# Graph network forward pass: edge convolution, neighbour-mean layers and row normalisation

A Trainium2 kernel in raw Bass, and a series of changes to it. Each change is traced through the code, then its result is given.

The kernel cuts the edges into `CHUNKS` chunks of 512 and the nodes into `UNITS` units of 1024 rows. Each engine runs its own queue of stages (among them `edge1`, `edge2`, `edge3`, `dense`, `edge5`, `edge6`), and `steps` unrolls the first and last trips around a `Fori` over pairs, so that `p` picks one of two buffer slots. The gpsimd queue gathers and scatters rows through indices staged in `idx_stage`; the sync queue loads and stores dense rows; the tensor, scalar and vector queues do products, activations, statistics and running sums. Buffers such as `xb`, `ob`, `rl` and `tr` are reused from stage to stage. Counted semaphores such as `b_y`, `l_x` and `l_bst` order writes against the reads before them.

## The inputs

The reference program's inputs, by name, type and shape:

~~~text
x: float32 [100000, 128]
src: int32 [25000]
dst: int32 [25000]
L0_gnn_theta_w: float32 [128, 128]
L0_gnn_phi_w: float32 [128, 128]
L0_gnn_fc1_w: float32 [128, 128]
L0_gnn_bn0_g: float32 [128]
L0_gnn_bn0_b: float32 [128]
L0_gnn_bn1_g: float32 [128]
L0_gnn_bn1_b: float32 [128]
L1_gnn_W1l: float32 [128, 128]
L1_gnn_b1l: float32 [128]
L1_gnn_W1r: float32 [128, 128]
L1_gnn_W2l: float32 [128, 128]
L1_gnn_b2l: float32 [128]
L1_gnn_W2r: float32 [128, 128]
~~~

## The kernel

This version passes the check below. Parts that the changes do not touch are left out, as marked.

~~~python
import concourse.bass as bass
from concourse import mybir
from contextlib import ExitStack
def gnn_program(nc, x, src, dst, theta_w, phi_w, fc1_w, bn0_g, bn0_b, bn1_g, bn1_b,
                w1l, b1, w1r, w2l, b2, w2r, out):
    f32, i32, bf16, u8 = mybir.dt.float32, mybir.dt.int32, mybir.dt.bfloat16, mybir.dt.uint8
    ALU, ACT, AX = mybir.AluOpType, mybir.ActivationFunctionType, mybir.AxisListType
    P = 128
    N, C = x.shape
    E = src.shape[0]
    EPS = 1e-5
    T = 4
    CH = T * P
    CHUNKS = -(-E // CH)
    EP = CHUNKS * CH
    TILES = EP // P
    LASTN = E - (CHUNKS - 1) * CH
    B = 2
    Q = TILES // B
    G = 8
    UN = G * P
    UNITS = -(-N // UN)
    HALF = UN // 2
    Z = P
    PZ = 80
    assert E % P and CHUNKS % 2 == 1 and TILES == B * Q and Q <= P and N % PZ == 0 and UNITS == 2 * CHUNKS
    def scratch(name, shape, dt):
        return nc.dram_tensor(name, shape, dt, kind="Internal").ap()
# ... lines 29 to 38 left out
    with ctx:
        def sb(name, shape, dt=f32):
            return ctx.enter_context(nc.sbuf_tensor(name, shape, dt))
        def pb(name, shape):
            return ctx.enter_context(nc.psum_tensor(name, shape, f32))
        def sem(name):
            return ctx.enter_context(nc.semaphore(name))
        def sems(name):
            return [sem(f"{name}{k}") for k in range(2)]
# ... lines 48 to 83 left out
        dT = sb("dT", [P, 2, CH])
        bnE = sb("bnE", [P, CHUNKS, 6])
        mvE = sb("mvE", [P, 8])
        rl = sb("rl", [P, 2, CH])
        sc = sb("sc", [P, 2, CH])
        tr = sb("tr", [P, 2, CH])
        PA = pb("PA", [P, UN])
        PC = pb("PC", [P, UN])
        PE_ = [pb(f"PE{k}", [P, CH]) for k in range(4)]
        def ge(e, s, v):
            if not (isinstance(v, int) and v <= 0):
                e.wait_ge(s, v)
        def wait_apart(e, s, v):
            e.wait_ge(s, v)
            e.sem_inc(s_apart, 1)
        def steps(e, first, last, body, head=2, tail=0):
            i = first
            while i < last and (i < first + head or i % 2):
                body(i, i // 2, i % 2)
                i += 1
            stop = max(i // 2, (last - tail) // 2)
            if stop > i // 2:
                with e.Fori(i // 2, stop) as j:
                    body(j * 2, j, 0)
                    body(j * 2 + 1, j, 1)
            for i in range(2 * stop if stop > i // 2 else i, last):
                body(i, i // 2, i % 2)
        def half(t, h):
            return t[:, h * HALF:(h + 1) * HALF]
        def tiles(ap, n):
            return ap.rearrange("p (t c) -> p t c", t=n)
        def cols(i):
            return bass.ds(i * CH, CH)
        s_apart = sem("waited")
        s_par, s_tlay, s_w = sem("params_loaded"), sem("targets_loaded"), sem("weights_loaded")
        s_pad, s_pads = sem("pad_tiles_set"), sem("padded_rows_written")
        s_zero, s_same, s_sameb = sem("tables_zeroed"), sem("same_row_written"), sem("same_loaded")
        s_id, s_cst = sem("identity_built"), sem("constants_set")
        s_row, s_dv, s_rowT, s_carry, s_carryT = (sem(n) for n in (
            "row_ready", "dve_setup", "row_transposed", "carry_ready", "carry_transposed"))
# ... lines 124 to 129 left out
        b_sq, b_red, b_std2, b_r2, b_out = (sem(n) for n in ("squares_ready", "squares_summed", "std2_ready", "rstd2_ready", "unit_out"))
        p_idx = sem("indices_staged")
        e_g, e_sp = sems("x_rows_gathered"), sems("x_rows_spilled")
        e_dd, e_T, e_ev, e_mm, e_c, e_bn = (sem(n) for n in (
            "difference_ready", "rows_transposed", "columns_ready", "edge_product", "edge_copied", "edge_stats"))
        m_st, m_aff = sem("norm_std"), sem("norm_affine")
        f_r, f_mm, f_c = sem("relu0_ready"), sem("fc1_done"), sem("fc1_copied")
        q_set, q_get = sems("positions_set"), sems("positions_got")
        q_max = sem("positions_masked")
        k_r, k_sc, k_T, k_m = sem("relu1_ready"), sem("sum0_ready"), sem("sum0_transposed"), sem("mean0_ready")
        k_st = sems("mean0_stored")
# ... lines 141 to 143 left out
        l_T, l_ev, l_sc, l_t, l_tu, l_h, l_hr, l_w2, l_b = (sem("l_" + n) for n in (
            "y_transposed", "y_columns", "sum1_ready", "sum1_projected", "t1_ready", "h_product", "h_ready", "w2_done", "base2_ready"))
        l_tst, l_bst = sems("t1_stored"), sems("base2_stored")
        o_g, o_b, o_st = sems("t1_gathered"), sems("base2_loaded"), sems("rows_scattered")
        o_h, o_r, o_sc, o_a, o_m, o_z, o_sq, o_red, o_std, o_rs, o_out = (sem("o_" + n) for n in (
            "h_product", "h_ready", "sum2_ready", "sum2_projected", "mean2_ready", "z_ready", "squares_ready",
            "squares_summed", "std_ready", "rstd_ready", "out_ready"))
        RL = 7
        rl_i = sq[:, :]
        def lay_i(k):
            return tiles(ob[:, k // 2, (k % 2) * HALF:(k % 2) * HALF + B * P].bitcast(i32), B)[0:Q]
        def lay(k):
            t = (xb[:, 0], xb[:, 1], yb, yT, hT)[k // 4] if k >= 8 else xb[:, k // 4]
            return tiles(t[:, (k % 4) * B * P:(k % 4) * B * P + B * P], B)[0:Q]
        START, S_, EIDX, SCAN, CNT, INV, ENDF, DM, DSC, XDI, SRCF, ONE = range(12)
        SAME8 = tiles(dT[:, 0, 0:B * P // 4].bitcast(u8), B)[0:Q]
# ... lines 160 to 164 left out
        def unit_rows(t, u):
            at = N - UN if isinstance(u, int) and u == UNITS - 1 else u * UN
            return t[bass.ds(at, UN), :].rearrange("(p g) c -> p (g c)", p=P)
        def chunk_rows(tab, i):
            return tab[bass.ds(i * CH + Z, CH), :].rearrange("(t p) c -> p t c", p=P)
        @block.sync
        def _(sp):
            for k, w in enumerate((theta_w, phi_w, fc1_w, w1l, w1r, w2l, w2r)):
                sp.dma_start(w_in[:, k, :], w).then_inc(s_w, 16)
            sp.wait_ge(s_pad, 1)
            sp.dma_start(dst_pad[bass.ds(1, E)], dst).then_inc(s_pads, 16)
            sp.dma_start(src_pad[bass.ds(0, E)], src).then_inc(s_pads, 16)
            sp.dma_start(dst_pad[bass.ds(0, 1)].rearrange("(a n) -> a n", a=1), idx_stage[0:1, 0, 0:1]).then_inc(s_pads, 16)
            sp.dma_start(dst_pad[bass.ds(1 + E, EP + 1 - E)].rearrange("(a n) -> a n", a=1),
                         pos_idx[0:1, 0:EP + 1 - E]).then_inc(s_pads, 16)
            sp.dma_start(src_pad[bass.ds(E, EP - E)].rearrange("(a n) -> a n", a=1),
                         row_of[0:1, 0:EP - E]).then_inc(s_pads, 16)
            sp.wait_ge(s_pads, 80)
            for k in range(3):
                sp.dma_start(lay_i(k), dst_pad[bass.ds(k, EP)].rearrange("(b q n) -> q b n", b=B, q=Q)).then_inc(s_tlay, 16)
            sp.dma_start(lay_i(3), src_pad.rearrange("(b q n) -> q b n", b=B, q=Q)).then_inc(s_tlay, 16)
            for k, v in enumerate((bn0_g, bn0_b, bn1_g, bn1_b, b1)):
# ... lines 187 to 192 left out
            sp.dma_start(position.rearrange("(p n) a -> p (n a)", p=PZ),
                         edge_cols[0:PZ, 0:N // PZ].bitcast(i32)).then_inc(s_zero, 16)
            sp.dma_start(mean0_tab[0:Z, :], edge_cols[:, 0:C]).then_inc(s_zero, 16)
            sp.dma_start(t1_tab[0:Z, :], edge_cols[:, 0:C]).then_inc(s_zero, 16)
            sp.wait_ge(s_idx, 1)
            def load_unit(u, j, p):
                ge(sp, b_y, u - 1)
                sp.dma_start(xb[:, p, :], unit_rows(x, u)).then_inc(b_x[p], 16)
            def store_unit(u, j, p):
                ge(sp, b_out, u + 1)
                if isinstance(u, int) and u == UNITS - 1:
                    sp.wait_ge(b_st[1 - p], 16 * (j + 1))
                sp.dma_start(unit_rows(out, u), ob[:, p, :]).then_inc(b_st[p], 16)
            def edge1(i, j, p):
                load_unit(i, j, p)
                sp.wait_ge(e_g[p], 128 * (j + 1))
                sp.dma_start(xs_spill[i] if isinstance(i, int) else xs_spill[bass.ds(i, 1)].rearrange("a p n -> (a p) n"),
                             g1[:, p, 0:CH]).then_inc(e_sp[p], 16)
                sp.dma_start(xd_spill[i] if isinstance(i, int) else xd_spill[bass.ds(i, 1)].rearrange("a p n -> (a p) n"),
                             g1[:, p, CH:2 * CH]).then_inc(e_sp[p], 16)
                if isinstance(i, int) and i == 0:
                    return
                store_unit(i - 1, *((i - 1) // 2, 1 - p) if isinstance(i, int) else (j - 1 + p, 1 - p))
            steps(sp, 0, CHUNKS, edge1)
            def store_mean0(i, j, p):
                sp.wait_ge(k_m, i + 1)
                sp.dma_start(chunk_rows(mean0_tab, i), tiles(tr[:, p, :], T)).then_inc(k_st[p], 16)
            steps(sp, 0, CHUNKS, store_mean0)
            def dense(u, j, p):
                load_unit(u, j, p)
                store_unit(u - 1, *((u - 1) // 2, 1 - p) if isinstance(u, int) else (j - 1 + p, 1 - p))
            steps(sp, CHUNKS, UNITS, dense, tail=2)
            store_unit(UNITS - 1, (UNITS - 1) // 2, (UNITS - 1) % 2)
            sp.wait_ge(k_st[0], 16 * ((CHUNKS + 1) // 2))
            sp.wait_ge(k_st[1], 16 * (CHUNKS // 2))
            sp.wait_ge(e_sp[0], 32 * ((CHUNKS + 1) // 2))
            sp.wait_ge(e_sp[1], 32 * (CHUNKS // 2))
            sp.wait_ge(b_y, UNITS)
            def at(t, i):
                return t[i] if isinstance(i, int) else t[bass.ds(i, 1)].rearrange("a p n -> (a p) n")
            def load5(i, j, p):
                ge(sp, l_x, i - 1)
                sp.dma_start(xb[:, p, 0:CH], at(xs_spill, i)).then_inc(l_ld[p], 16)
                sp.dma_start(xb[:, p, CH:2 * CH], at(xd_spill, i)).then_inc(l_ld[p], 16)
                sp.dma_start(tiles(ob[:, p, CH:2 * CH], T), chunk_rows(mean0_tab, i)).then_inc(l_ld[p], 16)
            def store5(i, j, p):
                sp.wait_ge(l_tu, i + 1)
                sp.dma_start(chunk_rows(t1_tab, i), tiles(tr[:, p, :], T)).then_inc(l_tst[p], 16)
                sp.wait_ge(l_b, i + 1)
                sp.dma_start(at(base2, i), rl[:, p, :]).then_inc(l_bst[p], 16)
            def edge5(i, j, p):
                load5(i, j, p)
                if not (isinstance(i, int) and i == 0):
                    store5(i - 1, *((i - 1) // 2, 1 - p) if isinstance(i, int) else (j - 1 + p, 1 - p))
            steps(sp, 0, CHUNKS, edge5)
            store5(CHUNKS - 1, (CHUNKS - 1) // 2, (CHUNKS - 1) % 2)
            sp.wait_ge(l_bst[0], 16 * ((CHUNKS + 1) // 2))
            sp.wait_ge(l_bst[1], 16 * (CHUNKS // 2))
            sp.wait_ge(l_y, CHUNKS)
            def load6(i, j, p):
                ge(sp, o_z, i - 1)
                sp.dma_start(xb[:, p, 0:CH], at(base2, i)).then_inc(o_b[p], 16)
            steps(sp, 0, CHUNKS, load6)
        @block.gpsimd
        def _(gp):
            gp.memset(ident[:, :], 0.0).then_inc(s_id, 1)
            gp.wait_ge(s_id, 1)
# ... lines 260 to 268 left out
            def rows(i, j, p):
                ge(gp, e_sp[p], 32 * j)
                ge(gp, e_dd, i - 1)
                ge(gp, e_T, i - 1)
                gp.tensor_copy(idx_stage[:, p, :], gather1[:, i, :] if isinstance(i, int)
                               else gather1[:, bass.ds(i, 1), :].rearrange("p a n -> p (a n)")).then_inc(p_idx, 1)
                wait_apart(gp, p_idx, i + 1)
                for t in range(2 * T):
                    gp.indirect_dma_start(g1[:, p, t * C:(t + 1) * C], None, x,
                                          bass.IndirectOffsetOnAxis(ap=idx_stage[:, p, t:t + 1], axis=0)).then_inc(e_g[p], 16)
            steps(gp, 0, CHUNKS, rows)
            gp.wait_ge(s_zero, 48)
            P1 = CHUNKS
            def set_pos(i, j, p):
                ge(gp, q_set[p], 64 * j)
                gp.tensor_copy(idx_stage[:, p, 0:T], scat_idx[:, bass.ds(i * T, T)]).then_inc(p_idx, 1)
                gp.tensor_copy(val_stage[:, p, :], row_of[:, bass.ds(i * T, T)]).then_inc(p_idx, 1)
                wait_apart(gp, p_idx, P1 + 2 * i + 2)
                for t in range(T):
                    gp.indirect_dma_start(position, bass.IndirectOffsetOnAxis(ap=idx_stage[:, p, t:t + 1], axis=0),
                                          val_stage[:, p, t:t + 1], None, bounds_check=N - 1, oob_is_err=False).then_inc(q_set[p], 16)
            gp.wait_ge(e_g[0], 128 * ((CHUNKS + 1) // 2))
            gp.wait_ge(e_g[1], 128 * (CHUNKS // 2))
            steps(gp, 0, CHUNKS, set_pos)
            gp.wait_ge(q_set[0], 64 * ((CHUNKS + 1) // 2))
            gp.wait_ge(q_set[1], 64 * (CHUNKS // 2))
            P2 = 3 * CHUNKS
            def mask_pos(i, j, p):
                wait_apart(gp, q_get[p], 64 * (j + 1))
                gp.tensor_scalar(max_stage[:, p, :], got_stage[:, p, :], lane[:, 0:1], None, ALU.max).then_inc(q_max, 1)
                wait_apart(gp, q_max, 2 * i + 1)
                gp.tensor_copy(pos_idx[:, bass.ds(i * T, T)], max_stage[:, p, :]).then_inc(q_max, 1)
            def get_pos(i, j, p):
                ge(gp, q_max, 2 * i - 2)
                gp.tensor_copy(idx_stage[:, p, 0:T], gather1[:, i, 0:T] if isinstance(i, int)
                               else gather1[:, bass.ds(i, 1), 0:T].rearrange("p a n -> p (a n)")).then_inc(p_idx, 1)
                wait_apart(gp, p_idx, P2 + i + 1)
                for t in range(T):
                    gp.indirect_dma_start(got_stage[:, p, t:t + 1], None, position,
                                          bass.IndirectOffsetOnAxis(ap=idx_stage[:, p, t:t + 1], axis=0)).then_inc(q_get[p], 16)
                if not (isinstance(i, int) and i == 0):
                    mask_pos(i - 1, *((i - 1) // 2, 1 - p) if isinstance(i, int) else (j - 1 + p, 1 - p))
            steps(gp, 0, CHUNKS, get_pos)
            mask_pos(CHUNKS - 1, (CHUNKS - 1) // 2, (CHUNKS - 1) % 2)
            wait_apart(gp, q_max, 2 * CHUNKS)
            gp.wait_ge(k_st[0], 16 * ((CHUNKS + 1) // 2))
            gp.wait_ge(k_st[1], 16 * (CHUNKS // 2))
            gp.wait_ge(b_st[0], 16 * (UNITS // 2))
            gp.wait_ge(b_st[1], 16 * (UNITS // 2))
            P3 = 4 * CHUNKS
            def gather5(i, j, p):
                ge(gp, l_x, i - 1)
                gp.tensor_copy(idx_stage[:, p, 0:T], pos_idx[:, bass.ds(i * T, T)]).then_inc(p_idx, 1)
                wait_apart(gp, p_idx, P3 + i + 1)
                for t in range(T):
                    gp.indirect_dma_start(ob[:, p, t * C:(t + 1) * C], None, mean0_tab,
                                          bass.IndirectOffsetOnAxis(ap=idx_stage[:, p, t:t + 1], axis=0)).then_inc(l_g[p], 16)
            steps(gp, 0, CHUNKS, gather5)
            gp.wait_ge(l_tst[0], 16 * ((CHUNKS + 1) // 2))
            gp.wait_ge(l_tst[1], 16 * (CHUNKS // 2))
            P4 = 5 * CHUNKS
            def gather6(i, j, p):
                ge(gp, o_h, i - 1)
                gp.tensor_copy(idx_stage[:, p, 0:T], pos_idx[:, bass.ds(i * T, T)]).then_inc(p_idx, 1)
                if isinstance(i, int) and i < 2:
                    wait_apart(gp, p_idx, P4 + i + 1)
                else:
                    wait_apart(gp, p_idx, P4 + 2 * i - 1)
                for t in range(T):
                    gp.indirect_dma_start(g1[:, p, t * C:(t + 1) * C], None, t1_tab,
                                          bass.IndirectOffsetOnAxis(ap=idx_stage[:, p, t:t + 1], axis=0)).then_inc(o_g[p], 16)
            def scatter6(i, j, p):
                ge(gp, o_st[p], 64 * j)
                gp.wait_ge(o_out, i + 1)
                gp.tensor_copy(idx_stage[:, p, T:2 * T], scat_idx[:, bass.ds(i * T, T)]).then_inc(p_idx, 1)
                wait_apart(gp, p_idx, P4 + 2 * CHUNKS - 1 + i - (CHUNKS - 2) if isinstance(i, int) and i >= CHUNKS - 2 else P4 + 2 * i + 4)
                for t in range(T):
                    gp.indirect_dma_start(out, bass.IndirectOffsetOnAxis(ap=idx_stage[:, p, T + t:T + t + 1], axis=0),
                                          ob[:, p, t * C:(t + 1) * C], None, bounds_check=N - 1, oob_is_err=False).then_inc(o_st[p], 16)
            gather6(0, 0, 0)
            gather6(1, 0, 1)
            def turn6(i, j, p):
                gather6(i, j, p)
                scatter6(i - 2, j - 1, p)
            steps(gp, 2, CHUNKS, turn6, head=0)
            scatter6(CHUNKS - 2, (CHUNKS - 2) // 2, (CHUNKS - 2) % 2)
            scatter6(CHUNKS - 1, (CHUNKS - 1) // 2, (CHUNKS - 1) % 2)
            gp.wait_ge(o_st[0], 64 * ((CHUNKS + 1) // 2))
            gp.wait_ge(o_st[1], 64 * (CHUNKS // 2))
            gp.wait_ge(s_zero, 48)
        def prev(i, j, p):
            return (i - 1, (i - 1) // 2, 1 - p) if isinstance(i, int) else (i - 1, j - 1 + p, 1 - p)
        @block.scalar
        def _(act):
            def root(o, i, s, e):
                return act.activation(o, i, ACT.Sqrt, bias=eps[:, 0:1], scale=s)
            def unit_front(u, j, p):
                act.wait_ge(b_var, u + 1)
                root(small[:, 3, :], small[:, 2, :], 1.0 / C, EPS).then_inc(b_std, 1)
                first = isinstance(u, int) and u == 0
                if not first:
                    unit_squares(*prev(u, j, p))
            def unit_squares(u, j, p):
                act.wait_ge(b_w2, 2 * u + 2)
                ge(act, b_red, u)
                act.activation(sq[:, :], PC[:, :], ACT.Square).then_inc(b_sq, 1)
            def unit_root2(u, j, p):
                act.wait_ge(b_red, u + 1)
                root(small[:, 6, :], small[:, 5, :], 1.0 / C, EPS).then_inc(b_std2, 1)
            def unit_back(u, j, p):
                for h in range(2):
                    act.wait_ge(b_T, 2 * u + 1 + h)
                    ge(act, b_w2, 2 * u - 1 + h)
                    act.activation(half(yT, h), half(PA, h), ACT.Copy).then_inc(b_yT, 1)
                if not (isinstance(u, int) and u == 0):
                    unit_root2(*prev(u, j, p))
                for h in range(2):
                    act.wait_ge(b_w1, 2 * u + 1 + h)
                    act.activation(half(hT, h), half(PA, h), ACT.Relu, bias=par[:, 4:5]).then_inc(b_h, 1)
# ... lines 388 to 398 left out
            def edge1(i, j, p):
                act.wait_ge(e_T, i + 1)
                ge(act, e_mm, i)
                act.activation(dT[:, 0, :], PE_[0][:, :], ACT.Copy).then_inc(e_ev, 1)
                act.activation(dT[:, 1, :], PE_[1][:, :], ACT.Copy).then_inc(e_ev, 1)
                unit_front(i, j, p)
                act.wait_ge(e_mm, i + 1)
                act.activation(edge_cols[:, cols(i)], PE_[2][:, :], ACT.Copy).then_inc(e_c, 1)
                unit_back(i, j, p)
            steps(act, 0, CHUNKS, edge1)
            act.wait_ge(m_aff, 1)
            act.activation(mvE[:, 2:3], mvE[:, 1:2], ACT.Sqrt, bias=eps[:, 0:1]).then_inc(m_st, 1)
            act.wait_ge(m_aff, 3)
            def edge2(i, j, p):
                ge(act, f_mm, i - 1)
                act.activation(rl[:, p, :], edge_cols[:, cols(i)], ACT.Relu, bias=mvE[:, 4:5], scale=mvE[:, 3:4]).then_inc(f_r, 1)
            steps(act, 0, CHUNKS, edge2)
            act.wait_ge(m_aff, 4)
            act.activation(mvE[:, 2:3], mvE[:, 1:2], ACT.Sqrt, bias=eps[:, 0:1]).then_inc(m_st, 1)
            act.wait_ge(m_aff, 6)
            def edge3(i, j, p):
                ge(act, k_sc, i - 1)
                act.activation(rl[:, p, :], edge_cols[:, cols(i)], ACT.Relu, bias=mvE[:, 4:5], scale=mvE[:, 3:4]).then_inc(k_r, 1)
            steps(act, 0, CHUNKS, edge3)
            def dense(u, j, p):
                unit_front(u, j, p)
                unit_back(u, j, p)
            steps(act, CHUNKS, UNITS, dense)
            last = (UNITS - 1, (UNITS - 1) // 2, (UNITS - 1) % 2)
            unit_squares(*last)
            unit_root2(*last)
            def h5(i, j, p):
                act.wait_ge(l_h, i + 1)
                act.activation(dT[:, 0, :], PE_[1][:, :], ACT.Relu, bias=par[:, 4:5]).then_inc(l_hr, 1)
                act.wait_ge(l_w2, i + 1)
                ge(act, l_bst[p], 16 * j)
                act.activation(rl[:, p, :], PE_[2][:, :], ACT.Copy).then_inc(l_b, 1)
            def edge5(i, j, p):
                act.wait_ge(l_var, i + 1)
                root(small[:, 3, :], small[:, 2, :], 1.0 / C, EPS).then_inc(l_std, 1)
                act.wait_ge(l_T, 2 * i + 1)
                act.activation(edge_cols[:, cols(i)], half(PA, 0), ACT.Copy).then_inc(l_ev, 1)
                act.wait_ge(l_T, 2 * i + 2)
                ge(act, l_w2, i - 1)
                act.activation(half(yT, p), half(PA, 1), ACT.Copy).then_inc(l_ev, 1)
                if not (isinstance(i, int) and i == 0):
                    h5(*prev(i, j, p))
            steps(act, 0, CHUNKS, edge5)
            h5(CHUNKS - 1, (CHUNKS - 1) // 2, (CHUNKS - 1) % 2)
            def root6(i, j, p):
                act.wait_ge(o_red, i + 1)
                root(small[:, 6, 0:T], small[:, 5, 0:T], 1.0 / C, EPS).then_inc(o_std, 1)
            def edge6(i, j, p):
                act.wait_ge(o_h, i + 1)
                ge(act, o_sc, i - 1)
                act.activation(rl[:, p, :], PE_[0][:, :], ACT.Relu, bias=par[:, 4:5]).then_inc(o_r, 1)
                if not (isinstance(i, int) and i == 0):
                    root6(*prev(i, j, p))
                act.wait_ge(o_z, i + 1)
                act.activation(half(sq, p), tr[:, p, :], ACT.Square).then_inc(o_sq, 1)
            act.wait_ge(l_bst[0], 16 * ((CHUNKS + 1) // 2))
            act.wait_ge(l_bst[1], 16 * (CHUNKS // 2))
            steps(act, 0, CHUNKS, edge6)
            root6(CHUNKS - 1, (CHUNKS - 1) // 2, (CHUNKS - 1) % 2)
        @block.tensor
        def _(pe):
            pe.wait_ge(s_id, 2)
            pe.wait_ge(s_cst, 1)
            pe.wait_ge(s_row, 1)
            for b in range(B):
                last = pe.matmul(row_ps[:, b * Q:(b + 1) * Q], lay(SCAN)[:, b, P - 1:P], ident[0:Q, 0:Q], start=True, stop=True)
            last.then_inc(s_rowT, 1)
            pe.wait_ge(s_carry, 1)
            for b in range(B):
# ... lines 473 to 487 left out
            def unit(u, j, p):
# ... lines 489 to 498 left out
                for h in range(2):
                    pe.wait_ge(b_h, 2 * u + 1 + h)
                    pe.matmul(half(PC, h), ones_bf[:, :], b2_rows[:, :], start=True, stop=False)
                    for t in range(4 * h, 4 * h + 4):
                        o = PC[:, t * P:(t + 1) * P]
                        pe.matmul(o, hT[:, t * P:(t + 1) * P], w2rT[:, :], start=False, stop=False)
                        last = pe.matmul(o, yT[:, t * P:(t + 1) * P], centre[:, :], start=False, stop=t % 4 == 3)
                    last.then_inc(b_w2, 1)
            def edge1(i, j, p):
                pe.wait_ge(e_dd, i + 1)
                for t in range(T):
                    pe.transpose(PE_[0][:, t * P:(t + 1) * P], dx[:, t * C:(t + 1) * C], ident[:, :])
                for t in range(T):
                    last = pe.transpose(PE_[1][:, t * P:(t + 1) * P], g1[:, p, t * C:(t + 1) * C], ident[:, :])
                last.then_inc(e_T, 1)
                pe.wait_ge(e_ev, 2 * i + 2)
                ge(pe, e_c, i)
                pe.matmul(PE_[2][:, :], thT[:, :], dT[:, 0, :], start=True, stop=False)
                pe.matmul(PE_[2][:, :], phT[:, :], dT[:, 1, :], start=False, stop=True).then_inc(e_mm, 1)
                unit(i, j, p)
            steps(pe, 0, CHUNKS, edge1)
            def edge2(i, j, p):
                pe.wait_ge(f_r, i + 1)
                ge(pe, f_c, i - 1)
                pe.matmul(PE_[p][:, :], fcT[:, :], rl[:, p, :], start=True, stop=True).then_inc(f_mm, 1)
            steps(pe, 0, CHUNKS, edge2)
            def edge3(i, j, p):
                pe.wait_ge(k_sc, i + 1)
                ge(pe, k_m, i - 1)
                for t in range(T):
                    last = pe.transpose(PE_[p][:, t * P:(t + 1) * P], sc[:, p, t * P:(t + 1) * P], ident[:, :])
                last.then_inc(k_T, 1)
# ... lines 531 to 547 left out
            def project5(i, j, p):
                pe.wait_ge(l_sc, i + 1)
                ge(pe, l_tu, i)
                for t in range(T):
                    last = pe.matmul(PE_[0][:, t * C:(t + 1) * C], sc[:, p, t * P:(t + 1) * P], w1lT[:, :], start=True, stop=True)
                last.then_inc(l_t, 1)
            def edge5(i, j, p):
                first = isinstance(i, int) and i == 0
                if not first:
                    project5(*prev(i, j, p))
                pe.wait_ge(l_y, i + 1)
                ge(pe, l_sc, i)
                ge(pe, l_ev, 2 * i)
                for h in range(2):
                    for t in range(4 * h, 4 * h + 4):
                        last = pe.transpose(PA[:, t * P:(t + 1) * P], yb[:, t * P:(t + 1) * P], ident[:, :])
                    last.then_inc(l_T, 1)
                if not first:
                    tail5(*prev(i, j, p))
# ... lines 567 to 570 left out
            def edge6(i, j, p):
                pe.wait_ge(o_g[p], 64 * (j + 1))
                ge(pe, o_r, i)
                pe.matmul(PE_[0][:, :], w1rT[:, :], edge_cols[:, cols(i)], start=True, stop=False)
                for t in range(T):
                    last = pe.matmul(PE_[0][:, t * P:(t + 1) * P], g1[:, p, t * C:(t + 1) * C], ident[:, :], start=False, stop=t == T - 1)
                last.then_inc(o_h, 1)
                pe.wait_ge(o_sc, i + 1)
                ge(pe, o_m, i)
                for t in range(T):
                    last = pe.matmul(PE_[1][:, t * C:(t + 1) * C], sc[:, p, t * P:(t + 1) * P], w2lT[:, :], start=True, stop=True)
                last.then_inc(o_a, 1)
            steps(pe, 0, CHUNKS, edge6)
        @block.vector
        def _(dve):
            n = [0]
            def link(ins):
                n[0] += 1
                ins.then_inc(s_dv, 1)
                dve.wait_ge(s_dv, n[0])
# ... lines 591 to 624 left out
            def col(k):
                at = (k // 2) * HALF + (k % 2) * TILES
                return lay_ps[:, at:at + TILES]
# ... lines 628 to 641 left out
            dve.tensor_scalar(w2lT[:, :], PE_[3][:, P:2 * P], w_mean[:, 6:7], None, ALU.add)
            dve.tensor_scalar(w2rT[:, :], PE_[3][:, 2 * P:3 * P], w_mean[:, 7:8], None, ALU.add).then_inc(s_wR, 2)
            dve.wait_ge(s_par, 96)
            link(dve.tensor_reduce(w_mean[:, 0:1], b2_all[:, :], AX.X, ALU.add))
# ... lines 646 to 656 left out
            def spread(v, k):
                return v.unsqueeze(2).to_broadcast([P, k, C])
            def moments(z, k, s_bn, s_q, s_var, i):
                for t in range(k):
                    last = dve.bn_stats(bn[:, t, :], z[:, t * C:(t + 1) * C])
                last.then_inc(s_bn, 1)
                dve.wait_ge(s_bn, i + 1)
                dve.tensor_tensor(small[:, 0, 0:k], bn[:, 0:k, 1], bn[:, 0:k, 4], ALU.subtract)
                dve.tensor_tensor(small[:, 1, 0:k], bn[:, 0:k, 2], bn[:, 0:k, 5], ALU.add).then_inc(s_q, 1)
                dve.wait_ge(s_q, 2 * i + 1)
                dve.scalar_tensor_tensor(small[:, 4, 0:k], small[:, 0, 0:k], C / 4.0, small[:, 0, 0:k], ALU.mult, ALU.mult).then_inc(s_q, 1)
                dve.wait_ge(s_q, 2 * i + 2)
                dve.tensor_tensor(small[:, 2, 0:k], small[:, 4, 0:k], small[:, 1, 0:k], ALU.add).then_inc(s_var, 1)
            def unit_a(u, j, p):
                dve.wait_ge(b_x[p], 16 * (j + 1))
                dve.scalar_tensor_tensor(xb[:, p, :], xb[:, p, :], 0.0, xb[:, p, :], ALU.max, ALU.add).then_inc(b_z, 1)
                dve.wait_ge(b_z, u + 1)
                moments(xb[:, p, :], G, b_bn, b_q, b_var, u)
            def unit_b(u, j, p):
                dve.wait_ge(b_std, u + 1)
                dve.reciprocal(small[:, 7, :], small[:, 3, :]).then_inc(b_r, 1)
                ge(dve, b_T, 2 * u)
                dve.wait_ge(b_r, u + 1)
                dve.tensor_tensor(tiles(yb[:, :], G), tiles(xb[:, p, :], G), spread(small[:, 7, :], G), ALU.mult).then_inc(b_y, 1)
            def unit_c(u, j, p):
                dve.wait_ge(b_sq, u + 1)
                dve.tensor_reduce(small[:, 5, :], tiles(sq[:, :], G), AX.X, ALU.add).then_inc(b_red, 1)
                dve.wait_ge(b_std2, u + 1)
                dve.reciprocal(small[:, 0, :], small[:, 6, :]).then_inc(b_r2, 1)
                ge(dve, b_st[p], 16 * j)
                dve.wait_ge(b_r2, u + 1)
                dve.tensor_tensor(tiles(ob[:, p, :], G), tiles(PC[:, :], G), spread(small[:, 0, :], G), ALU.mult).then_inc(b_out, 1)
            def edge1(i, j, p):
                dve.wait_ge(e_g[p], 128 * (j + 1))
                ge(dve, e_T, i)
                dve.tensor_tensor(dx[:, :], g1[:, p, CH:2 * CH], g1[:, p, 0:CH], ALU.subtract).then_inc(e_dd, 1)
                unit_a(i, j, p)
                unit_b(i, j, p)
                dve.wait_ge(e_c, i + 1)
                end = isinstance(i, int) and i == CHUNKS - 1
                w = LASTN if end else CH
                dve.bn_stats(bnE[:, i, :] if isinstance(i, int) else bnE[:, bass.ds(i, 1), :].rearrange("p a n -> p (a n)"),
                             edge_cols[:, bass.ds(i * CH, w)]).then_inc(e_bn, 1)
                if not (isinstance(i, int) and i == 0):
                    unit_c(*prev(i, j, p))
            steps(dve, 0, CHUNKS, edge1, tail=1)
            def norm(g, b, k):
                dve.wait_ge(e_bn, (k + 1) * CHUNKS)
                dve.bn_aggr(mvE[:, 0:2], bnE[:, :, :].rearrange("p n s -> p (n s)")).then_inc(m_aff, 1)
                dve.wait_ge(m_st, k + 1)
                link(dve.reciprocal(mvE[:, 5:6], mvE[:, 2:3]))
                dve.tensor_tensor(mvE[:, 3:4], mvE[:, 5:6], par[:, g:g + 1], ALU.mult).then_inc(m_aff, 1)
                dve.wait_ge(m_aff, 3 * k + 2)
                link(dve.tensor_tensor(mvE[:, 6:7], mvE[:, 0:1], mvE[:, 3:4], ALU.mult))
                dve.tensor_tensor(mvE[:, 4:5], par[:, b:b + 1], mvE[:, 6:7], ALU.subtract).then_inc(m_aff, 1)
            norm(0, 1, 0)
            def edge2(i, j, p):
                dve.wait_ge(f_mm, i + 1)
                end = isinstance(i, int) and i == CHUNKS - 1
                dve.bn_stats(bnE[:, i, :] if isinstance(i, int) else bnE[:, bass.ds(i, 1), :].rearrange("p a n -> p (a n)"),
                             PE_[p][:, 0:LASTN if end else CH]).then_inc(e_bn, 1)
                dve.tensor_copy(edge_cols[:, cols(i)], PE_[p][:, :]).then_inc(f_c, 1)
            steps(dve, 0, CHUNKS, edge2, tail=1)
            dve.wait_ge(f_c, CHUNKS)
            norm(2, 3, 1)
            def mean0(i, j, p):
                dve.wait_ge(k_T, i + 1)
                ge(dve, k_st[p], 16 * j)
                dve.tensor_tensor(tiles(tr[:, p, :], T), tiles(PE_[p][:, :], T),
                                  spread(inv_cnt[:, bass.ds(i * T, T)], T), ALU.mult).then_inc(k_m, 1)
            dve.wait_ge(s_sameb, 32)
            def edge3(i, j, p):
                dve.wait_ge(k_r, i + 1)
                ge(dve, k_T, i - 1)
                ge(dve, k_sc, i)
                first = isinstance(i, int) and i == 0
                dve.tensor_tensor_scan(sc[:, p, :], same[:, cols(i)], rl[:, p, :],
                                       0.0 if first else sc[:, 1 - p, CH - 1:CH], ALU.mult, ALU.add).then_inc(k_sc, 1)
                if not first:
                    mean0(*prev(i, j, p))
            steps(dve, 0, CHUNKS, edge3)
            end = (CHUNKS - 1, (CHUNKS - 1) // 2, (CHUNKS - 1) % 2)
            mean0(*end)
            def dense(u, j, p):
                unit_a(u, j, p)
                unit_b(u, j, p)
                unit_c(*prev(u, j, p))
            steps(dve, CHUNKS, UNITS, dense)
            unit_c(UNITS - 1, (UNITS - 1) // 2, (UNITS - 1) % 2)
            def sum1(i, j, p):
                dve.wait_ge(l_ev, 2 * i + 1)
                ge(dve, l_t, i - 1)
                ge(dve, l_sc, i)
                first = isinstance(i, int) and i == 0
                dve.tensor_tensor_scan(sc[:, p, :], same[:, cols(i)], edge_cols[:, cols(i)],
                                       0.0 if first else sc[:, 1 - p, CH - 1:CH], ALU.mult, ALU.add).then_inc(l_sc, 1)
            def t1(i, j, p):
                dve.wait_ge(l_t, i + 1)
                ge(dve, l_tst[p], 16 * j)
                ge(dve, l_h, i - 1)
                dve.tensor_tensor(tiles(tr[:, p, :], T), tiles(PE_[0][:, :], T),
                                  spread(inv_cnt[:, bass.ds(i * T, T)], T), ALU.mult).then_inc(l_tu, 1)
            def edge5(i, j, p):
                first = isinstance(i, int) and i == 0
                dve.wait_ge(l_ld[p], 48 * (j + 1))
                dve.wait_ge(l_g[p], 64 * (j + 1))
                ge(dve, l_T, 2 * i)
                ge(dve, l_y, i)
                dve.tensor_tensor(hT[:, :], xb[:, p, :], ob[:, p, :], ALU.add).then_inc(l_z, 1)
                dve.wait_ge(l_z, i + 1)
                dve.scalar_tensor_tensor(sq[:, :], hT[:, :], 0.0, xb[:, p, :], ALU.max, ALU.add).then_inc(l_x, 1)
                dve.wait_ge(l_x, i + 1)
                moments(sq[:, :], G, l_bn, l_q, l_var, i)
                if not first:
                    sum1(*prev(i, j, p))
                dve.wait_ge(l_std, i + 1)
                dve.reciprocal(small[:, 7, :], small[:, 3, :]).then_inc(l_r, 1)
                dve.wait_ge(l_r, i + 1)
                dve.tensor_tensor(tiles(yb[:, :], G), tiles(sq[:, :], G), spread(small[:, 7, :], G), ALU.mult).then_inc(l_y, 1)
                if not first:
                    t1(*prev(i, j, p))
            steps(dve, 0, CHUNKS, edge5)
            sum1(*end)
            t1(*end)
            dve.wait_ge(l_bst[0], 16 * ((CHUNKS + 1) // 2))
            dve.wait_ge(l_bst[1], 16 * (CHUNKS // 2))
            dve.wait_ge(l_tst[0], 16 * ((CHUNKS + 1) // 2))
            dve.wait_ge(l_tst[1], 16 * (CHUNKS // 2))
            def sum_squares(i, j, p):
                dve.wait_ge(o_sq, i + 1)
                dve.tensor_reduce(small[:, 5, 0:T], tiles(half(sq, p), T), AX.X, ALU.add).then_inc(o_red, 1)
            def normalise(i, j, p):
                dve.wait_ge(o_std, i + 1)
                dve.reciprocal(small[:, 7, 0:T], small[:, 6, 0:T]).then_inc(o_rs, 1)
                ge(dve, o_st[p], 64 * j)
                dve.wait_ge(o_rs, i + 1)
                dve.tensor_tensor(tiles(ob[:, p, 0:CH], T), tiles(tr[:, p, :], T), spread(small[:, 7, 0:T], T), ALU.mult).then_inc(o_out, 1)
            def edge6(i, j, p):
# ... lines 795 to 798 left out
                dve.tensor_tensor_scan(sc[:, p, :], same[:, cols(i)], rl[:, p, :],
                                       0.0 if first else sc[:, 1 - p, CH - 1:CH], ALU.mult, ALU.add).then_inc(o_sc, 1)
                if not first:
                    sum_squares(*prev(i, j, p))
                dve.wait_ge(o_a, i + 1)
                dve.tensor_tensor(tiles(dx[:, :], T), tiles(PE_[1][:, :], T),
                                  spread(inv_cnt[:, bass.ds(i * T, T)], T), ALU.mult).then_inc(o_m, 1)
                dve.wait_ge(o_b[p], 16 * (j + 1))
                dve.wait_ge(o_m, i + 1)
# ... lines 808 to 813 left out
_NAMES = ['x', 'src', 'dst', 'L0_gnn_theta_w', 'L0_gnn_phi_w', 'L0_gnn_fc1_w', 'L0_gnn_bn0_g', 'L0_gnn_bn0_b',
          'L0_gnn_bn1_g', 'L0_gnn_bn1_b', 'L1_gnn_W1l', 'L1_gnn_b1l', 'L1_gnn_W1r', 'L1_gnn_W2l', 'L1_gnn_b2l',
          'L1_gnn_W2r']
def kernel(**inputs):
# ... lines 818 to 823 left out
    for name in _NAMES:
        a = _np.ascontiguousarray(inputs[name])
        arrays[f"in_{name}"] = a
        args.append(nc.dram_tensor(f"in_{name}", a.shape, _mybir.dt.from_np(a.dtype), kind="ExternalInput").ap())
    shape = inputs['x'].shape
    args.append(nc.dram_tensor("out_rows", shape, _mybir.dt.float32, kind="ExternalOutput").ap())
# ... lines 830 to 833 left out
~~~

## The check

Each version is built for the chip and then run in the instruction-level simulator with its race detector on. The run must end, and the outputs must be finite and agree with the reference within bounds. A version can fail by a data race (a PSUM bank conflict among them), a semaphore race, a deadlock, NaN or inf, wrong values, a read of memory that it has not written, or a refusal by the build. The simulator fills memory that was never written with NaN and refuses most reads of bytes that still belong to an earlier tile.

## Change 1, to the kernel above

~~~diff
--- before.py
+++ after.py
@@ -333,7 +333,7 @@
                 if isinstance(i, int) and i < 2:
                     wait_apart(gp, p_idx, P4 + i + 1)
                 else:
-                    wait_apart(gp, p_idx, P4 + 2 * i - 1)
+                    wait_apart(gp, p_idx, P4 + 2 * i)
                 for t in range(T):
                     gp.indirect_dma_start(g1[:, p, t * C:(t + 1) * C], None, t1_tab,
                                           bass.IndirectOffsetOnAxis(ap=idx_stage[:, p, t:t + 1], axis=0)).then_inc(o_g[p], 16)
@@ -456,8 +456,6 @@
                     root6(*prev(i, j, p))
                 act.wait_ge(o_z, i + 1)
                 act.activation(half(sq, p), tr[:, p, :], ACT.Square).then_inc(o_sq, 1)
-            act.wait_ge(l_bst[0], 16 * ((CHUNKS + 1) // 2))
-            act.wait_ge(l_bst[1], 16 * (CHUNKS // 2))
             steps(act, 0, CHUNKS, edge6)
             root6(CHUNKS - 1, (CHUNKS - 1) // 2, (CHUNKS - 1) % 2)
         @block.tensor
~~~

The change raises the `p_idx` value awaited in `gather6` from the third chunk on by one, and removes the scalar queue's two `l_bst` waits before its `edge6` loop. Two things are to be checked: whether `p_idx` can reach `P4 + 2 * i` at that point of the gpsimd queue, and whether the `base2` stores have read `rl` before the `Relu` in `edge6` overwrites it.

The copies of the earlier stages bring `p_idx` to `P4 = 5 * CHUNKS`. `gather6(0, 0, 0)` and `gather6(1, 0, 1)` raise it to `P4 + 2` under the untouched wait `P4 + i + 1`. In `turn6` at `i` = 2, `gather6` raises it to `P4 + 3` and now waits for `P4 + 4`. The next raise on this queue is in `scatter6(0)`, behind that wait, so the gpsimd queue stops there, with the gathers of chunks 0 and 1 already issued.

`CHUNKS` is odd, so the last `base2` store reads `rl[:, 0, :]` and brings `l_bst[0]` to `16 * ((CHUNKS + 1) // 2)`. The scalar queue's last `h5` waited only for `16 * j` with `j = (CHUNKS - 1) // 2`, one store short. In `edge6(0)` the `Relu` writes `rl[:, 0, :]` after `o_h` reaches 1. That needs `o_g[0]`, whose gathers wait for `l_tst`, the `t1_tab` stores, which `store5` issues before the `base2` store.

Nothing on this path covers the store's read of `rl`, a data race. It needs only chunk 0's gathers, so it is met before the stopped queue starves the others.

Verdict: it fails with a data race.

Result: the version failed with a data race.

~~~text
RaceCondition: Single-core race (core 0)
WRITE(rl) without proper synchronization with prior op READ(rl) that updates base2_stored0 to 400, but this WRITE only waited on base2_stored0 >= 384. The prior op is SDMA packets on HWDGE queue of SP (qSPDynamicHW) engines 0,1,2,3,4,5,6,7,8,9,10,11,12,13,14,15 (#614 on engine 0).
Prior Instruction I-350 :  SP DMACopy wait:S[l_base2_ready]>=49 out=[dt.float32@base2_set+3145728:[[512, 128], [1, 512]]] in=[dt.float32@rl_set:[[1024, 128], [1, 512]]] queue=qSPDynamicHW mode=Copy oob_is_err=True cce_op=AluOpType.bypass single_packet=False ant_dge_precooked=True  update:S[base2_stored0]+=16
[cut]
~~~

## Change 2, to the kernel above

~~~diff
--- before.py
+++ after.py
@@ -341,7 +341,7 @@
                 ge(gp, o_st[p], 64 * j)
                 gp.wait_ge(o_out, i + 1)
                 gp.tensor_copy(idx_stage[:, p, T:2 * T], scat_idx[:, bass.ds(i * T, T)]).then_inc(p_idx, 1)
-                wait_apart(gp, p_idx, P4 + 2 * CHUNKS - 1 + i - (CHUNKS - 2) if isinstance(i, int) and i >= CHUNKS - 2 else P4 + 2 * i + 4)
+                wait_apart(gp, p_idx, P4 + 2 * i + 3 if not (isinstance(i, int) and i == CHUNKS - 1) else P4 + 2 * CHUNKS)
                 for t in range(T):
                     gp.indirect_dma_start(out, bass.IndirectOffsetOnAxis(ap=idx_stage[:, p, T + t:T + t + 1], axis=0),
                                           ob[:, p, t * C:(t + 1) * C], None, bounds_check=N - 1, oob_is_err=False).then_inc(o_st[p], 16)
~~~

The change replaces the `p_idx` value awaited in `scatter6` with `P4 + 2 * i + 3` for every chunk but the last, which waits for `P4 + 2 * CHUNKS`. Two things are to be checked: whether the awaited value in `turn6` covers the copy into `idx_stage[:, p, T:2 * T]` that the scatter reads, and whether the two closing `scatter6` calls await the counts `p_idx` has there.

`p_idx` stands at `P4 + 2` after `gather6(0, 0, 0)` and `gather6(1, 0, 1)`. A `turn6` at step `k` runs `gather6(k)`, whose copy brings the count to `P4 + 2 * k - 1`, and waits for that value. Then `scatter6(k - 2)` copies `scat_idx` into `idx_stage[:, p, T:2 * T]`, which brings it to `P4 + 2 * k`. With `i = k - 2` that copy is number `P4 + 2 * i + 4`. The new wait asks for `P4 + 2 * i + 3`, the value `gather6` has already seen, so it passes at once.

The scatter then reads its indices from `idx_stage` with nothing to hold it until its own copy has finished. The Trainium skill's "GPSIMD Engine Reference" says that consecutive Pool instructions are no barrier between the Q7 cores; completion gates only what waits on the semaphore. The `o_out` wait concerns `ob`, not this copy.

The closing calls count correctly. The loop ends at `P4 + 2 * CHUNKS - 2`; `scatter6(CHUNKS - 2, ...)` reaches and awaits `P4 + 2 * CHUNKS - 1`, and the last one `P4 + 2 * CHUNKS`. The fault is in `turn6`, from its first scatter on: a data race on `idx_stage`.

Verdict: it fails with a data race.

Result: the version failed with a data race.

~~~text
RaceCondition: Single-core race (core 0)
READ(idx_stage) without proper synchronization with prior op WRITE(idx_stage) which is Pool instruction #1349, but this READ is only synchronized with Pool instructions through #1344.
Prior Instruction I-1049 :  PL TensorCopy out=[dt.int32@idx_stage_set+4:[[16, 128], [1, 4]]] in=[dt.int32@scat_idx_set:R[Pool_tmp_1056][[196, 128], [1, 4]]]  update:S[indices_staged]++1
Current Instruction I-1066 :  PL DMACopy out=[dt.float32@out_rows_set:[[128, 100000], [1, 128]]] in=[dt.float32@ob_set:[[2048, 128], [1, 128]], dt.int32@idx_stage_set+4:[[16, 128], [1, 1]], R[Pool_val_99999_1064]] queue=qPoolDynamic mode=Copy oob_is_err=False cce_op=AluOpType.bypass single_packet=False ant_dge_precooked=False  update:S[rows_scattered0]+=16
~~~

## Change 3, to the kernel above

This one passes the check and is taken as given; later changes start from it.

~~~diff
--- before.py
+++ after.py
@@ -108,6 +108,10 @@
                     body(j * 2 + 1, j, 1)
             for i in range(2 * stop if stop > i // 2 else i, last):
                 body(i, i // 2, i % 2)
+        def prev(i, j, p):
+            return (i - 1, (i - 1) // 2, 1 - p) if isinstance(i, int) else (i - 1, j - 1 + p, 1 - p)
+        def following(i, j, p):
+            return (i + 1, (i + 1) // 2, 1 - p) if isinstance(i, int) else (i + 1, j + p, 1 - p)
         def half(t, h):
             return t[:, h * HALF:(h + 1) * HALF]
         def tiles(ap, n):
@@ -203,8 +207,9 @@
                 if isinstance(u, int) and u == UNITS - 1:
                     sp.wait_ge(b_st[1 - p], 16 * (j + 1))
                 sp.dma_start(unit_rows(out, u), ob[:, p, :]).then_inc(b_st[p], 16)
+            load_unit(0, 0, 0)
             def edge1(i, j, p):
-                load_unit(i, j, p)
+                load_unit(*following(i, j, p))
                 sp.wait_ge(e_g[p], 128 * (j + 1))
                 sp.dma_start(xs_spill[i] if isinstance(i, int) else xs_spill[bass.ds(i, 1)].rearrange("a p n -> (a p) n"),
                              g1[:, p, 0:CH]).then_inc(e_sp[p], 16)
@@ -212,15 +217,16 @@
                              g1[:, p, CH:2 * CH]).then_inc(e_sp[p], 16)
                 if isinstance(i, int) and i == 0:
                     return
-                store_unit(i - 1, *((i - 1) // 2, 1 - p) if isinstance(i, int) else (j - 1 + p, 1 - p))
+                store_unit(*prev(i, j, p))
             steps(sp, 0, CHUNKS, edge1)
             def store_mean0(i, j, p):
                 sp.wait_ge(k_m, i + 1)
                 sp.dma_start(chunk_rows(mean0_tab, i), tiles(tr[:, p, :], T)).then_inc(k_st[p], 16)
             steps(sp, 0, CHUNKS, store_mean0)
             def dense(u, j, p):
-                load_unit(u, j, p)
-                store_unit(u - 1, *((u - 1) // 2, 1 - p) if isinstance(u, int) else (j - 1 + p, 1 - p))
+                if not (isinstance(u, int) and u == UNITS - 1):
+                    load_unit(*following(u, j, p))
+                store_unit(*prev(u, j, p))
             steps(sp, CHUNKS, UNITS, dense, tail=2)
             store_unit(UNITS - 1, (UNITS - 1) // 2, (UNITS - 1) % 2)
             sp.wait_ge(k_st[0], 16 * ((CHUNKS + 1) // 2))
@@ -240,11 +246,13 @@
                 sp.dma_start(chunk_rows(t1_tab, i), tiles(tr[:, p, :], T)).then_inc(l_tst[p], 16)
                 sp.wait_ge(l_b, i + 1)
                 sp.dma_start(at(base2, i), rl[:, p, :]).then_inc(l_bst[p], 16)
+            load5(0, 0, 0)
             def edge5(i, j, p):
-                load5(i, j, p)
+                if not (isinstance(i, int) and i == CHUNKS - 1):
+                    load5(*following(i, j, p))
                 if not (isinstance(i, int) and i == 0):
-                    store5(i - 1, *((i - 1) // 2, 1 - p) if isinstance(i, int) else (j - 1 + p, 1 - p))
-            steps(sp, 0, CHUNKS, edge5)
+                    store5(*prev(i, j, p))
+            steps(sp, 0, CHUNKS, edge5, tail=1)
             store5(CHUNKS - 1, (CHUNKS - 1) // 2, (CHUNKS - 1) % 2)
             sp.wait_ge(l_bst[0], 16 * ((CHUNKS + 1) // 2))
             sp.wait_ge(l_bst[1], 16 * (CHUNKS // 2))
@@ -307,7 +315,7 @@
                     gp.indirect_dma_start(got_stage[:, p, t:t + 1], None, position,
                                           bass.IndirectOffsetOnAxis(ap=idx_stage[:, p, t:t + 1], axis=0)).then_inc(q_get[p], 16)
                 if not (isinstance(i, int) and i == 0):
-                    mask_pos(i - 1, *((i - 1) // 2, 1 - p) if isinstance(i, int) else (j - 1 + p, 1 - p))
+                    mask_pos(*prev(i, j, p))
             steps(gp, 0, CHUNKS, get_pos)
             mask_pos(CHUNKS - 1, (CHUNKS - 1) // 2, (CHUNKS - 1) % 2)
             wait_apart(gp, q_max, 2 * CHUNKS)
@@ -356,8 +364,6 @@
             gp.wait_ge(o_st[0], 64 * ((CHUNKS + 1) // 2))
             gp.wait_ge(o_st[1], 64 * (CHUNKS // 2))
             gp.wait_ge(s_zero, 48)
-        def prev(i, j, p):
-            return (i - 1, (i - 1) // 2, 1 - p) if isinstance(i, int) else (i - 1, j - 1 + p, 1 - p)
         @block.scalar
         def _(act):
             def root(o, i, s, e):
~~~

## Change 4, on top of change 3

~~~diff
--- before.py
+++ after.py
@@ -246,13 +246,11 @@
                 sp.dma_start(chunk_rows(t1_tab, i), tiles(tr[:, p, :], T)).then_inc(l_tst[p], 16)
                 sp.wait_ge(l_b, i + 1)
                 sp.dma_start(at(base2, i), rl[:, p, :]).then_inc(l_bst[p], 16)
-            load5(0, 0, 0)
             def edge5(i, j, p):
-                if not (isinstance(i, int) and i == CHUNKS - 1):
-                    load5(*following(i, j, p))
+                load5(i, j, p)
                 if not (isinstance(i, int) and i == 0):
-                    store5(*prev(i, j, p))
-            steps(sp, 0, CHUNKS, edge5, tail=1)
+                    store5(i - 1, *((i - 1) // 2, 1 - p) if isinstance(i, int) else (j - 1 + p, 1 - p))
+            steps(sp, 0, CHUNKS, edge5)
             store5(CHUNKS - 1, (CHUNKS - 1) // 2, (CHUNKS - 1) % 2)
             sp.wait_ge(l_bst[0], 16 * ((CHUNKS + 1) // 2))
             sp.wait_ge(l_bst[1], 16 * (CHUNKS // 2))
~~~

The change puts the sync queue's `edge5` back to loading chunk `i` in its own step, without the leading `load5(0, 0, 0)` and without `tail=1`. Two things are to be checked: whether each chunk adds 48 to `l_ld[p]` exactly once, and whether the `l_x` wait in `load5` keeps `xb` and `ob` from being overwritten before the vector queue has read them.

`load5` issues three transfers of 16, so one call adds 48 to `l_ld[p]`. `steps(sp, 0, CHUNKS, edge5)` unrolls steps 0 and 1, runs pairs up to `CHUNKS - 2` in the `Fori`, and unrolls `CHUNKS - 1`; with `CHUNKS` odd, `tail=1` gave the same bounds. Each chunk is loaded once, and `48 * (j + 1)` counts the chunks of that parity up to the vector queue's own.

In chunk `i - 2` the vector queue reads `xb[:, p, :]` and `ob[:, p, :]` for `hT`, waits on `l_z`, reads `xb` again and brings `l_x` to `i - 1`. `load5(i)` waits for that value, so both reads are over. `load5(0)` and `load5(1)` remain the first two loads, behind `sp.wait_ge(b_y, UNITS)`.

Compared with the version it starts from, `store5(i - 1)` now precedes `load5(i + 1)`. It waits for `l_tu` and `l_b` at `i`, raised by `t1` and `h5` during step `i` of the vector and scalar queues. Those steps use chunk `i`, whose load is already issued, so no circle forms.

Verdict: it passes the check.

Result: the version passed the check.

## Change 5, on top of change 3

~~~diff
--- before.py
+++ after.py
@@ -224,9 +224,8 @@
                 sp.dma_start(chunk_rows(mean0_tab, i), tiles(tr[:, p, :], T)).then_inc(k_st[p], 16)
             steps(sp, 0, CHUNKS, store_mean0)
             def dense(u, j, p):
-                if not (isinstance(u, int) and u == UNITS - 1):
-                    load_unit(*following(u, j, p))
-                store_unit(*prev(u, j, p))
+                load_unit(u, j, p)
+                store_unit(u - 1, *((u - 1) // 2, 1 - p) if isinstance(u, int) else (j - 1 + p, 1 - p))
             steps(sp, CHUNKS, UNITS, dense, tail=2)
             store_unit(UNITS - 1, (UNITS - 1) // 2, (UNITS - 1) % 2)
             sp.wait_ge(k_st[0], 16 * ((CHUNKS + 1) // 2))
~~~

The change makes the sync queue's `dense` load unit `u` in its own step, while `edge1` keeps loading the unit after its own. Two things are to be checked: whether `b_x[p]` at `16 * (j + 1)` means that unit `u`'s own rows have landed for every `u` from `CHUNKS` on, and whether no load writes `xb[:, p, :]` while `unit_a` or `unit_b` uses it.

In the version it starts from, `edge1` calls `load_unit(*following(i, j, p))`, so its last step, `CHUNKS - 1`, loads unit `CHUNKS`. `CHUNKS` is odd, so this is load number `(CHUNKS + 1) // 2` of `xb[:, 1, :]`, after units 1, 3 and so on. It brings `b_x[1]` to `16 * ((CHUNKS + 1) // 2)`, exactly the `16 * (j + 1)` that `unit_a` awaits for unit `CHUNKS`. The changed `dense(CHUNKS)` calls `load_unit(u, j, p)` for the same unit, a second load that `unit_a` does not wait for.

That second load waits for `b_y` at `CHUNKS - 1`, reached by `unit_b` of unit `CHUNKS - 2` inside the `edge1` loop. On the sync queue it follows the last `store_mean0`, which waits for `k_m` at `CHUNKS`. The vector queue raises that in `mean0(*end)` and goes on to `unit_a(CHUNKS)`, which rewrites `xb[:, 1, :]` in place.

Both queues proceed from one event with no wait between them, so the transfer and `unit_a` write the same rows: a data race. The surplus 16 also frees `unit_a(CHUNKS + 2)` too early, but two units later.

Verdict: it fails with a data race.

Result: the version failed with a data race.

~~~text
RaceCondition: Single-core race (core 0)
WRITE(xb) without proper synchronization with prior op WRITE(xb) which is DVE instruction #1238, but this WRITE is only synchronized with DVE instructions through #1237. The current op is SDMA packets on HWDGE queue of SP (qSPDynamicHW) engines 0,1,2,3,4,5,6,7,8,9,10,11,12,13,14,15 (#272 on engine 0).
Prior Instruction I-3069 : DVE TensorScalarPtr wait:S[unit_loaded1]>=400 out=[dt.float32@xb_set+1024:[[2048, 128], [1, 1024]]] in=[dt.float32@xb_set+1024:[[2048, 128], [1, 1024]], 0, dt.float32@xb_set+1024:[[2048, 128], [1, 1024]]] op0=AluOpType.max reverse0=False op1=AluOpType.add reverse1=False apply_transpose=False is_tensor_scalar_addr=False is_scalar_tensor_tensor=True is_tensor_tensor_scan=False negate_second_output=False  update:S[z_ready]++1
[cut]
~~~
